# A change to a kernel

A Trainium2 kernel in raw Bass. Each change is traced through the code before it is run; then its result is given, and at the end why.

## The inputs

From the reference program:

~~~python
kernel_name = 'mk_flamingo_gated_d2_seqx_r4_1784e0'
~~~

The reference program's inputs, by name, type and shape:

~~~text
x: float32 [4, 512, 512]
itok_BxS_13_99985: int32 [4, 512]
ctx_2048: float32 [4, 512, 512]
g_xattn: float32 [2]
g_ffn: float32 [2]
L0_ffn_w_gate: float32 [2048, 512]
L0_ffn_w_up: float32 [2048, 512]
L0_ffn_w_down: float32 [512, 2048]
L1_xattn_gamma: float32 []
L1_ffn_gate_w: float32 [512, 64]
L1_ffn_bias: float32 [64]
L1_ffn_w_gate: float32 [64, 512, 192]
L1_ffn_w_up: float32 [64, 512, 192]
L1_ffn_w_down: float32 [64, 192, 512]
L1_ffn_ws_gate: float32 [512, 192]
L1_ffn_ws_up: float32 [512, 192]
L1_ffn_ws_down: float32 [192, 512]
~~~

## The kernel

This version passes the check below. Parts that the changes do not touch are left out, as marked.

~~~python
from contextlib import ExitStack, contextmanager
import numpy as np
import concourse.bass as bass
from concourse import mybir
F32 = mybir.dt.float32
BF16 = mybir.dt.bfloat16
FP8 = mybir.dt.float8e4
F32R = mybir.dt.float32r
I32 = mybir.dt.int32
I16 = mybir.dt.int16
ALU = mybir.AluOpType
ACT = mybir.ActivationFunctionType
AX = mybir.AxisListType
P = 128
D = 512
B, S = 4, 512
T = B * S
NT = T // P
KD = D // P
# ... lines 20 to 22 left out
SLOTS = NT + E0 - 1
# ... lines 24 to 36 left out
E1, TOPK, F1 = 64, 6, 192
GROUPS, TOPG = 8, 4
PERG = E1 // GROUPS
# ... lines 40 to 48 stand in the diff
    eng.wait_ge(sem, value)
def stand(eng):
    eng.nop(nofuse=True)
class Steps:
# ... lines 53 to 55 left out
    def link(self, ins, plain=False):
        ins.then_inc(self.sem, 1)
        self.fixed += 1
        self.eng.wait_ge(self.sem, self.fixed if self.turn is None else self.turn * self.per + self.fixed)
# ... lines 60 to 63 left out
    def loop(self, count, per):
        start = self.fixed
        with self.eng.Fori(0, count) as turn:
# ... lines 67 to 69 left out
        assert self.fixed - start == per, (self.fixed - start, per)
        self.fixed = start + count * per
def build(nc, x, ids, ctx, g_xattn, g_ffn, w_gate, w_up, w_down, gamma, gate_w, bias,
# ... lines 73 to 78 left out
    rows = nc.dram_tensor("rows", [ROWS, RW], F32, kind="Internal").ap()
    odd_sum = nc.dram_tensor("odd_sum", [ROWS, D], F32, kind="Internal").ap()
    with ExitStack() as st:
        def sb(name, shape, dt=F32):
            return st.enter_context(nc.sbuf_tensor(name, shape, dt))
        def sem(name):
            return st.enter_context(nc.semaphore(name))
# ... lines 86 to 93 left out
        SLAB = sb("SLAB", [P, 48 * 256])
        XNT = sb("XNT", [P, KD, T])
        ident = sb("ident", [P, P])
# ... lines 97 to 109 left out
        whole = [st.enter_context(nc.sbuf_tensor("ARENA", [P, ARENA_COLS], F32))]
        used = [0]
        def arena(cols, dt=F32):
            a = whole[0][:, used[0]:used[0] + cols]
            used[0] += cols
            assert used[0] <= whole[0].shape[1], used[0]
            return a if dt is F32 else a.bitcast(dt)
# ... lines 117 to 120 left out
        def bank(n, m=1):
            return PS[:, 512 * n:512 * (n + m)]
        x_in = sem("x_in")
        ids_in, g_in = sem("ids_in"), sem("g_in")
        c_in = [sem(f"c_in{b}") for b in range(B)]
# ... lines 126 to 131 left out
        h_in = [sem(f"h_in{r}") for r in range(5)]
        w_in = [sem(f"w_in{r}") for r in range(2)]
        h_stats, h_rstd, h_ready = sem("h_stats"), sem("h_rstd"), sem("h_ready")
# ... lines 135 to 141 left out
        used[0] = 0
# ... lines 143 to 206 left out
        yg_in = [sem(f"yg_in{r}") for r in range(4)]
# ... lines 208 to 214 left out
        used[0] = 0
# ... lines 216 to 257 left out
        stats3_ready, rstd3_ready, zero2_set, spare_stored, sw_in, bias_in = (
            sem(n) for n in ("stats3_ready", "rstd3_ready", "zero2_set", "spare_stored", "sw_in", "bias_in"))
        down_read = sem("down_read")
        (entered, ENTERED0), (x2_measured, X20) = (found, 1), (counted, 2)
        (halves_in, HALVES0), (queries_in, QUERIES0) = (w_in, 48 * NT // 2), (x_in, 16 * NT // 2)
        rstd2_ready, q_ready, s_done, max_ready, e_ready, rec_ready = (
            sem(n) for n in ("rstd2_ready", "q_ready", "s_done", "max_ready", "e_ready", "rec_ready"))
# ... lines 265 to 276 stand in the diff
        PT = [[xnt_flat[:, (2 * h + r) * 4 * D:(2 * h + r + 1) * 4 * D].rearrange("p (k d) -> p k d", k=KD) for r in range(2)]
              for h in range(2)]
        nmax = arena(8).rearrange("p (r h) -> p r h", h=2)
        esum = arena(8).rearrange("p (r h) -> p r h", h=2)
        rec = arena(8).rearrange("p (r h) -> p r h", h=2)
        zero2 = arena(RW)
        assert used[0] <= GSIL
        used[0] = GSIL
# ... lines 285 to 294 left out
        PW = 7
        EGU, ED = 4 * KD * F1, 3 * D
        x_flat = X[:, :, :].rearrange("p i d -> p (i d)")
        ct_flat = CT[:, :, :, :].rearrange("p b k s -> p (b k s)")
        spots = [(SLAB[:, 0:EGU], SLAB[:, EGU:EGU + ED]),
# ... lines 300 to 307 left out
        ew_down_v = ew_down.rearrange("(t n) f d -> t (n f) d", n=2).rearrange("t (p m) d -> p t (m d)", m=3)
        def hidden_product(pe, places, gate_up, part, rhs):
            for k in range(KD):
                for n in ((0,), (0, 1), (1,))[part]:
# ... lines 312 to 326 stand in the diff
            own.link(pool.tensor_scalar(rstd[:, four], mv[:, four, 1], EPS, None, ALU.add))
            pool.tensor_tensor(rstd[:, four], rstd[:, four], neg_half[:, 0:1].to_broadcast([P, 4]), ALU.pow).then_inc(rstd3_ready, 1)
        xn_ready, xn_turned, xnt_out = (sem(n) for n in ("xn_ready", "xn_turned", "xnt_out"))
# ... lines 330 to 336 left out
        x_stored, STORED0 = ids_in, 16
# ... lines 338 to 342 left out
        used[0] = 0
        scores_sb = arena(NE).rearrange("p (i e) -> p i e", e=E1)
        xnb = arena(8 * D).rearrange("p (r d) -> p r d", r=8)
        ROUTE = used[0]
# ... lines 347 to 350 left out
        SHARED = used[0]
# ... lines 352 to 356 left out
        flip = arena(CAP)
# ... lines 358 to 362 left out
        assert used[0] <= KEPT
# ... lines 364 to 367 left out
        both = ct_flat[0:CAP, T:T + 2 * E1].rearrange("p (h e) -> p h e", h=2)
        list_c = ct_flat[0:CAP, T + 2 * E1:T + 3 * E1]
# ... lines 370 to 372 left out
        half_lists = ct_flat[:, NE:NE + CAP]
        emp = ct_flat[0:CAP, T + 3 * E1:T + 5 * E1].rearrange("p (n e) -> p n e", n=2)
# ... lines 375 to 381 left out
            return 2 * g + m + 1
        TURN = (0, 1, 4, 5)
        def rest_of(a):
# ... lines 385 to 391 stand in the diff
            sem(n) for n in ("row_turned", "bt_out", "gu6_done", "sil6_ready", "h6_ready", "h6_turned", "ht6_out", "y6_done",
# ... lines 393 to 398 stand in the diff
        used[0] = 0
        ssil_l, ub_l, hs_l = arena(SW), arena(D // 2), arena(SW)
        odd_l = SLAB[:, 0:KD * D].rearrange("p (n d) -> p n d", n=KD)
# ... lines 402 to 415 stand in the diff
            return spots[t % PW][1].rearrange("p (m d) -> p m d", m=3)
        with nc.Block() as block:
            @block.sync
            def _(sp):
# ... lines 420 to 424 left out
                sp.dma_start(idi[0:NT, :], ids_v).then_inc(ids_in, 16)
                for b in range(B):
                    sp.dma_start(X[:, 4 * b:4 * b + 4, :], ctx_v[:, 4 * b:4 * b + 4, :]).then_inc(c_in[b], 16)
                load_w(0)
                sp.dma_start(gates[:, 0:2], g_xattn.rearrange("(a n) -> a n", a=1).to_broadcast([P, 2])).then_inc(g_in, 16)
                sp.dma_start(gates[:, 2:4], g_ffn.rearrange("(a n) -> a n", a=1).to_broadcast([P, 2])).then_inc(g_in, 16)
                sp.dma_start(gam[:, :], gamma.rearrange("(a n) -> a n", a=1).to_broadcast([P, 1])).then_inc(g_in, 16)
                sp.wait_ge(h_in[0], 16)
# ... lines 433 to 441 left out
                sp.dma_start(hn[:, 1, :], gain_v[:, 0, :]).then_inc(yg_in[0], 16)
                def turn_i(i, h):
                    sp.wait_ge(iq_ready, 2 * i + h + 1)
                    need(sp, down_done, i)
                    sp.wait_ge(halves_in[h], HALVES0 + 16 * i)
                    sp.dma_start_transpose(IT[:, HI * h:HI * (h + 1)].rearrange("p (k s) -> p k s", s=P),
                                           qi[:, i % 2, h, :]).then_inc(halves_in[h], 16)
# ... lines 449 to 469 left out
                sp.dma_start(gw, gate_w.rearrange("(p k) e -> p k e", k=KD)).then_inc(bias_in, 16)
                sp.dma_start(biasb, bias.rearrange("(a n) -> a n", a=1).to_broadcast([P, E1])).then_inc(bias_in, 16)
                sp.dma_start(wsgu[:, 0], sw_gate.rearrange("(p k) f -> p k f", k=KD)).then_inc(sw_in, 16)
                sp.dma_start(wsgu[:, 1], sw_up.rearrange("(p k) f -> p k f", k=KD)).then_inc(sw_in, 16)
                sp.dma_start(wsd[:, 0, :], sw_down[0:P, :]).then_inc(sw_in, 16)
                for h in range(2):
                    sp.dma_start(wsd[h * FR:(h + 1) * FR, 1, :], sw_down[P:F1, :]).then_inc(sw_in, 16)
                sp.wait_ge(zero2_set, 1)
                sp.dma_start(rows[T:ROWS, :], zero2[0:CAP, :]).then_inc(spare_stored, 16)
                sp.dma_start(out[T:ROWS, :], zero2[0:CAP, 0:D]).then_inc(spare_stored, 16)
                sp.dma_start(odd_sum[T:ROWS, :], zero2[0:CAP, 0:D]).then_inc(spare_stored, 16)
                sp.dma_start(odd_sum[NS * P:T, :].rearrange("(i p) d -> p i d", p=P),
                             zero2[:, 0:D].unsqueeze(1).to_broadcast([P, KD, D])).then_inc(spare_stored, 16)
                sp.wait_ge(spare_stored, 64)
# ... lines 484 to 490 left out
                load_pair(sp, 2)
                load_pair(sp, 3)
                sp.wait_ge(rw_ready, 2)
                sp.dma_start(rows_v[:, :, D:RW], selw).then_inc(rw_stored, 16)
                for i in range(NS):
                    sp.wait_ge(sh_ready, i + 1)
                    sp.dma_start(odd_v[:, i, :], sh[:, i % KD, :]).then_inc(sh_stored[i % KD], 16)
                    if i == 3:
                        sp.wait_ge(sgu_done, 2 * (GCH - 1))
                        load_pair(sp, 4)
                sp.wait_ge(idx_ready, 1)
# ... lines 502 to 510 stand in the diff
                sp.wait_ge(added[1], 16 * PAIRS)
                sp.dma_start(odd_l, odd_sum[NS * P:T, :].rearrange("(n p) d -> p n d", p=P)).then_inc(odd_in, 16)
# ... lines 513 to 516 left out
            def _(pool):
                own = steps(pool, "pool")
                own.link(pool.memset(ident[:, :], 0.0))
                own.link(pool.affine_select(out=ident[:, :], in_=ident[:, :], compare_op=ALU.not_equal, fill=1.0,
                                            base=0, pattern=[[-1, P]], channel_multiplier=1))
                own.link(pool.tensor_copy(ident_b[:, :], ident[:, :]))
# ... lines 523 to 535 left out
                def gather(j):
                    need(pool, h_turned, j - HR + 1)
                    pool.indirect_dma_start(hin[:, j % HR, :], None, x_rows,
                                            bass.IndirectOffsetOnAxis(ap=token[:, j:j + 1], axis=0)).then_inc(h_in[j % HR], 16)
                def deviation(j):
# ... lines 541 to 544 left out
                    pool.tensor_scalar(hrs[:, r, 1:2], hmv[:, r, 0:1], hrs[:, r, 0:1], -1.0, ALU.mult, ALU.mult).then_inc(h_rstd, 1)
# ... lines 546 to 580 left out
                for n, (low, high) in enumerate(PARTS[1:], 1):
                    pool.dma_start(X[:, low:high, :], gain_v[:, low:high, :], accum_op=ALU.add).then_inc(yg_in[n], 16)
# ... lines 583 to 611 left out
                def back_i(i, h, par):
                    pool.wait_ge(ic_ready, i * 2 + (h + 1))
                    if i >= 2:
                        pool.wait_ge(halves_in[h], HALVES0 + 16 * (i - 1))
# ... lines 616 to 656 left out
                for s in range(STEPS4):
# ... lines 658 to 660 left out
                    for h in range(2):
                        last = pool.tensor_tensor(prob[s % 4][:, h, :], prob[s % 4][:, h, :],
                                                  rec[:, s % 4, h:h + 1].to_broadcast([P, D]), ALU.mult)
# ... lines 664 to 674 left out
                pool.affine_select(out=flip, in_=flip, compare_op=ALU.not_equal, fill=1.0, base=1 - CAP,
                                   pattern=[[1, CAP]], channel_multiplier=1).then_inc(iota2_set, 1)
# ... lines 677 to 681 left out
                        cols = (slice(0, D), slice(D, SW))[m]
                        pool.tensor_tensor(hs[g % 2][:, cols], ssil[:, cols], ub[:, cols], ALU.mult).then_inc(hs_ready, 1)
                for g in range(GCH - 1):
# ... lines 685 to 691 stand in the diff
                    need(pool, added[e % 2], e // 2 * 16)
                    pool.wait_ge(o_ready, e + 1)
                    pool.indirect_dma_start((out, odd_sum)[e % 2], bass.IndirectOffsetOnAxis(ap=idx[0:CAP, e:e + 1], axis=0),
                                            ob[0:CAP, e % OR, :], None, compute_op=ALU.add).then_inc(added[e % 2], 16)
                pool.wait_ge(idx_ready, 1)
                pool.wait_ge(rw_stored, 16)
                for r in range(4):
                    pool.wait_ge(xn_stored[r], XN0 + 16 * NT // 8)
                for e in range(GR):
                    gather(e)
# ... lines 702 to 713 stand in the diff
                pool.wait_ge(merged, 16)
                pool.wait_ge(shared_stored, 16 * KD)
            @block.vector
            def _(dve):
                own = steps(dve, "dve")
                own.link(dve.memset(scan[:, :, 0:PAD, :], 0.0))
                dve.wait_ge(ids_in, 16)
# ... lines 721 to 735 left out
                while stride < NT:
                    own.link(dve.tensor_tensor(scan[:, 1 - a, PAD:], scan[:, a, PAD:], scan[:, a, PAD - stride:PAD + NT - stride], ALU.add))
# ... lines 738 to 740 left out
                own.link(dve.tensor_tensor(cmp, total.unsqueeze(2).to_broadcast([P, E0, NT]),
                                           cnt[:, 12:12 + NT].unsqueeze(1).to_broadcast([P, E0, NT]), ALU.is_gt))
                own.link(dve.tensor_reduce(cnt[:, 0:4], cmp, AX.X, ALU.add))
                own.link(dve.tensor_tensor(bases, cnt[:, 0:4].unsqueeze(1).to_broadcast([P, E0, E0]), lower, ALU.mult))
# ... lines 745 to 771 left out
                dve.scalar_tensor_tensor(out=token, in0=cnt[:, 64:64 + SLOTS], scalar=float(P), in1=bank(3)[:, 0:SLOTS],
                                         op0=ALU.mult, op1=ALU.add).then_inc(token_ready, 1)
# ... lines 774 to 778 left out
                dve.tensor_tensor(target, pads[:, 0, :], token, ALU.add).then_inc(target_ready, 1)
# ... lines 780 to 784 left out
                def scales(n):
# ... lines 786 to 789 left out
                    dve.tensor_scalar(winv[:, n % 4, :].bitcast(I16), wm[:, n % 4, :, 0].bitcast(I16), -1.0, float(254 << 7),
                                      ALU.mult, ALU.add).then_inc(winv_ready, 1)
                def push(n):
                    dve.wait_ge(ws_ready, n + 1)
                    dve.scalar_tensor_tensor(out=wu, in0=ws[:, n % 2, :], scalar=W_BASE, in1=wy[:, n % 2, :],
                                             op0=ALU.add, op1=ALU.add).then_inc(wu_ready, 1)
                def pull(n):
                    dve.wait_ge(wu_ready, n + 1)
                    dve.scalar_tensor_tensor(out=wc[:, n % 2, :], in0=ws[:, n % 2, :], scalar=W_BASE, in1=wu,
                                             op0=ALU.add, op1=ALU.subtract).then_inc(wc_ready, 1)
# ... lines 800 to 803 left out
                    dve.tensor_tensor(twos(wq[:, n % 2, :]), twos(wc[:, n % 2, :]),
                                      wm[:, n % 4].unsqueeze(2).to_broadcast([P, NB3, BLK // 2, 2]), ALU.mult).then_inc(wq_ready, 1)
                def twos(a):
                    return a.rearrange("p (b n two) -> p b n two", n=BLK // 2, two=2)
                def measure(j):
                    dve.wait_ge(h_in[j % HR], 16 * (j // HR) + 16)
# ... lines 810 to 845 left out
                def enter(i):
                    dve.wait_ge(yg_in[next(n for n, (low, high) in enumerate(PARTS) if low <= i < high)], 16)
# ... lines 848 to 879 left out
                def leave(i):
                    dve.wait_ge(down_done, i + 1)
                    dve.scalar_tensor_tensor(out=X[:, i, :], in0=bank(7), scalar=tgate[:, 5:6], in1=X[:, i, :],
                                             op0=ALU.mult, op1=ALU.add).then_inc(down_read, 1)
# ... lines 884 to 892 left out
                def first_tile():
                    dve.wait_ge(yg_in[0], 16)
# ... lines 895 to 934 left out
                def leave_v(i):
                    dve.wait_ge(pv_done, i + 1)
                    dve.scalar_tensor_tensor(out=X[:, i, :], in0=bank(VBANK), scalar=tgate[:, 4:5], in1=X[:, i, :],
                                             op0=ALU.mult, op1=ALU.add).then_inc(x_added, 1)
# ... lines 939 to 993 left out
                for g in range(1, GROUPS4):
                    if g == GROUPS4 - 2:
                        dve.wait_ge(p_turned, 2 * STEPS4)
                        dve.wait_ge(spare_stored, 64)
# ... lines 998 to 1029 left out
                dve.wait_ge(bias_in, 32)
# ... lines 1031 to 1035 left out
                def route(h):
                    first, count = NT // 2 * h, NT // 2
                    tiles = slice(first, first + count)
                    half = count * E1
# ... lines 1040 to 1075 left out
                def weights(h):
# ... lines 1077 to 1079 left out
                    own.link(dve.tensor_reduce(rsum[:, tiles], selw[:, tiles], AX.X, ALU.add))
# ... lines 1081 to 1088 left out
                for n in range(CAP // 8):
                    eight = half_lists[:, 8 * n:8 * n + 8]
                    if n == CAP // 8 - 1:
# ... lines 1092 to 1096 left out
                dve.tensor_copy(both, bank(7)[0:CAP, 0:2 * E1].rearrange("p (h e) -> p h e", h=2)).then_inc(list_ready, 1)
                dve.wait_ge(list_ready, 2)
                dve.wait_ge(list_turned, 2)
                own.link(dve.scalar_tensor_tensor(out=list_c, in0=both[:, 0, :], scalar=0.0, in1=bank(7)[0:CAP, 2 * E1:3 * E1],
                                                  op0=ALU.is_equal, op1=ALU.mult))
                own.link(dve.tensor_tensor(list_c, list_c, both[:, 0, :], ALU.add))
                dve.tensor_scalar(emp[:, 0, :], list_c, 0.0, None, ALU.is_equal)
                own.link(dve.tensor_scalar(emp[:, 1, :], list_c, -1.0, float(T), ALU.mult, ALU.add))
# ... lines 1105 to 1139 stand in the diff
                dve.wait_ge(ub_ready, 2 * GCH - 1)
                dve.tensor_tensor(hs_l[:, D:SW], ssil_l[:, D:SW], ub_l, ALU.mult).then_inc(hs_ready, 1)
                dve.wait_ge(even_in, EVEN0 + 16)
                dve.wait_ge(odd_in, 16)
                own.link(dve.tensor_tensor(odd_l, odd_l, even_l, ALU.add))
                for n in range(KD):
                    dve.wait_ge(sd_done, NS + n + 1)
                    dve.scalar_tensor_tensor(out=odd_l[:, n, :], in0=bank((2, 3, 4, 5)[n]), scalar=tgate[:, 3:4], in1=odd_l[:, n, :],
                                             op0=ALU.mult, op1=ALU.add).then_inc(sh_ready, 1)
            @block.tensor
            def _(pe):
                def turn_ctx(t):
                    pe.wait_ge(c_in[t // 4], 16)
                    need(pe, ct_out, t - 1)
                    for k in range(KD):
                        last = pe.transpose(bank(4 + t % 2)[:, k * P:(k + 1) * P], X[:, t, k * P:(k + 1) * P], ident[:, :])
# ... lines 1156 to 1158 left out
                pe.transpose(bank(0)[:, 0:NT], idf[0:NT, :], ident[0:NT, 0:NT]).then_inc(id_turned, 1)
# ... lines 1160 to 1238 left out
                def gate_up(i, c, par):
# ... lines 1240 to 1257 left out
                def down_half(i, h):
# ... lines 1259 to 1262 left out
                    else:
                        pe.wait_ge(halves_in[h], HALVES0 + 16 * (i + 1))
# ... lines 1265 to 1364 left out
                pe.wait_ge(bias_in, 32)
# ... lines 1366 to 1391 left out
                def turn_keys():
                    pe.wait_ge(key_ready, 2)
                    pe.wait_ge(score_ready, 2)
                    for n in range(NT // 2):
                        last = pe.transpose(bank(2, 2)[:, n * P:(n + 1) * P], keyt_flat[:, n * P:(n + 1) * P], ident[:, :])
                        if n % 4 == 3:
                            last.then_inc(key_turned, 1)
                def turn_halves():
                    pe.wait_ge(list_ready, 1)
                    pe.transpose(bank(7)[0:CAP, 0:2 * E1], half_lists, ident[:, :]).then_inc(list_turned, 1)
                def turn_around():
                    pe.wait_ge(list_ready, 2)
                    pe.matmul(bank(7)[0:CAP, 2 * E1:3 * E1], flip[0:CAP, :], both[:, 1, :], start=True, stop=True).then_inc(list_turned, 1)
                pe.wait_ge(sw_in, 80)
# ... lines 1406 to 1415 left out
                    shared_two(1, two)
                shared_two(2, 0)
                turn_halves()
# ... lines 1419 to 1488 stand in the diff
                own = steps(act, "act")
                for t in range(NT):
                    act.wait_ge(c_turned, t + 1)
                    act.activation(CT[:, t // 4, :, (t % 4) * P:(t % 4 + 1) * P],
                                   bank(4 + t % 2).rearrange("p (k s) -> p k s", k=KD), ACT.Copy).then_inc(ct_out, 1)
                def normal_h(j):
                    r = j % 4
                    act.wait_ge(h_rstd, j + 1)
                    act.activation(hin[:, j % HR, :], hin[:, j % HR, :], ACT.Identity, scale=hrs[:, r, 0:1], bias=hrs[:, r, 1:2]).then_inc(h_ready, 1)
                def ht(j):
                    act.wait_ge(h_turned, j + 1)
                    need(act, z_done, j - 1)
                    act.activation(hT[:, j % 2, :], bank(0), ACT.Copy).then_inc(ht_out, 1)
                def silu(j):
                    act.wait_ge(z_done, j + 1)
                    need(act, a_ready, j - 1)
                    act.activation(sil[:, j % 2, :], bank(2 + j % 2), ACT.Silu).then_inc(sil_ready, 1)
                def at(j):
                    act.wait_ge(a_turned, j + 1)
                    need(act, y_done, j - 1)
                    act.activation(aT[:, j % 2, :], bank(1), ACT.Copy).then_inc(at_out, 1)
                def y(j):
                    act.wait_ge(y_done, j + 1)
                    need(act, y_stored[j % 2], 16 * (j // 2))
                    act.activation(ysb[:, j % 2, :], bank(4 + j % 2), ACT.Copy, scale=tgate[:, 0:1]).then_inc(y_out, 1)
# ... lines 1514 to 1517 left out
                def weights(n):
# ... lines 1519 to 1524 left out
                    act.activation(WDT[:, 4 * (n // 4):4 * (n // 4) + 4, r * P:(r + 1) * P], src[:, 2], ACT.Copy, scale=-1.0).then_inc(wq_out, 1)
# ... lines 1526 to 1558 left out
                def qt(i, par):
                    act.wait_ge(qh_turned, i + 1)
                    need(act, gu_done, i * 4 - 4)
                    act.activation(QT[:, par, :], bank(5).bitcast(BF16)[:, 0:D], ACT.Copy).then_inc(qt_out, 1)
                def silu_g(i, c):
                    act.wait_ge(gu_done, i * 4 + (c + 1))
                    need(act, inter_ready, i * 4 + (c - 1))
                    act.activation(gsil[:, c % 2, :], bank(c % 2), ACT.Silu, scale=float(2 ** A_SHIFT)).then_inc(gsil_ready, 1)
                def it(i, h):
                    act.wait_ge(it_turned, h + 1)
                    need(act, down_done, i)
                    act.activation(IT[:, HI * h:HI * (h + 1)], bank(5 + h).bitcast(BF16), ACT.Copy).then_inc(it_out, 1)
# ... lines 1571 to 1574 left out
                def enter(i):
                    act.wait_ge(yg_in[next(n for n, (low, high) in enumerate(PARTS) if low <= i < high)], 16)
# ... lines 1577 to 1611 left out
                def pt0(s):
# ... lines 1613 to 1616 left out
                    act.activation(PT[0][i % 2][:, :, c * P:(c + 1) * P],
                                   bank(turned_bank(s, 0)).rearrange("p (k d) -> p k d", k=KD), ACT.Copy).then_inc(pt0_out, 1)
# ... lines 1619 to 1626 left out
                def columns_out(low, high):
                    for i in range(low, high):
                        g = i // 4
                        act.wait_ge(xn_turned, i + 1)
                        act.activation(XG[:, g, :, (i - 4 * g) * P:(i - 4 * g + 1) * P], bank(TURN[i % 4]).rearrange("p (k s) -> p k s", k=KD), ACT.Copy).then_inc(xnt_out, 1)
                def logits_out(t):
                    act.wait_ge(lg_done, t + 1)
                    act.activation(lgb[:, t, :], bank(2), ACT.Copy).then_inc(lg_out, 1)
# ... lines 1635 to 1645 left out
                def shared_hidden(g, m):
# ... lines 1647 to 1649 left out
                    if m == 0:
                        act.activation(ssil[:, 0:D], bank(0), ACT.Silu).then_inc(ssil_ready, 1)
                        act.activation(ub[:, 0:D], bank(1), ACT.Copy).then_inc(ub_ready, 1)
                    else:
                        for odd in range(2):
                            last = act.activation(rest_of(ssil)[odd * FR:(odd + 1) * FR], tiles_of(bank(6)[0:FR, :], odd), ACT.Silu)
                        last.then_inc(ssil_ready, 1)
                        for odd in range(2):
                            last = act.activation(rest_of(ub)[odd * FR:(odd + 1) * FR], tiles_of(bank(6)[FR:2 * FR, :], odd), ACT.Copy)
                        last.then_inc(ub_ready, 1)
                def shared_out(g):
                    for n in range(4):
# ... lines 1662 to 1664 left out
                        act.activation(sh[:, n, :], bank((4, 5, 2, 3)[n]), ACT.Copy, scale=tgate[:, 3:4]).then_inc(sh_ready, 1)
                def keys_out(h):
                    act.wait_ge(key_turned, h + 1)
                    act.activation(keys[:, h * D:(h + 1) * D], bank(2 + h), ACT.Copy).then_inc(key_out, 1)
# ... lines 1669 to 1676 left out
                shared_out(0)
                shared_hidden(2, 0)
                shared_hidden(2, 1)
# ... lines 1680 to 1699 stand in the diff
                for odd in range(2):
                    last = act.activation(rest_of(ssil_l)[odd * FR:(odd + 1) * FR], tiles_of(bank(6)[0:FR, :], odd), ACT.Silu)
                last.then_inc(ssil_ready, 1)
                for odd in range(2):
                    last = act.activation(ub_l.rearrange("p (q c) -> p q c", q=2)[odd * FR:(odd + 1) * FR],
                                          tiles_of(bank(6)[FR:2 * FR, :], odd), ACT.Copy)
# ... lines 1706 to 1722 left out
~~~

## The check

Each version is built for the chip and then run in the instruction-level simulator with its race detector on. The run must end, and the outputs must be finite and agree with the reference within bounds. A version can fail by a data race, a semaphore race, a deadlock, NaN or inf, wrong values, a read of memory that it has not written, or a refusal by the build. The simulator fills memory that was never written with NaN and refuses most reads of bytes that still belong to an earlier tile.

## Change 1, to the kernel above

~~~diff
--- before.py
+++ after.py
@@ -40,9 +40,10 @@
 CAP = 2 * (2 * 256 * TOPK // E1)
 ROUTE_SCALE = 2.5
 FR = F1 - P
-ARENA_COLS = 14 * 1024
+ARENA_COLS = 15 * 1024 + 384
 ROWS = T + CAP
 RW = D + E1
+QW = P // 4
 def need(eng, sem, value):
     if isinstance(value, int) and value <= 0:
         return
@@ -265,12 +266,13 @@
         p_ready, p_turned, pt0_out, pt1_out = (sem(n) for n in ("p_ready", "p_turned", "pt0_out", "pt1_out"))
         pv_done, x_added, x3_ready = (sem(n) for n in ("pv_done", "x_added", "x3_ready"))
         ew_in = [(sem(f"ew_in{r}"), 0) for r in range(4)] + [(c_in[r], 16) for r in range(1, 4)]
+        ed_in = [(yg_in[r], 16) for r in range(4)] + [(h_in[r], 64) for r in range(3)]
         KEPT = ARENA_COLS - (2 * KD * F1 + 2 * D + KD * E1 + E1)
         used[0] = KEPT
+        gw = arena(KD * E1).rearrange("p (k e) -> p k e", k=KD)
+        biasb = arena(E1)
         wsgu = arena(2 * KD * F1).rearrange("p (n k f) -> p n k f", n=2, k=KD)
         wsd = arena(2 * D).rearrange("p (m d) -> p m d", m=2)
-        gw = arena(KD * E1).rearrange("p (k e) -> p k e", k=KD)
-        biasb = arena(E1)
         used[0] = 0
         qn = arena(2 * D).rearrange("p (r d) -> p r d", r=2)
         prob = [arena(2 * D).rearrange("p (h d) -> p h d", h=2)]
@@ -312,15 +314,21 @@
                     cols, dst = (slice(P, F1), places[part][n * FR:(n + 1) * FR]) if part == 1 else (slice(0, P), places[part])
                     last = pe.matmul(dst, gate_up[:, n, k, cols], rhs(k), start=(k == 0), stop=(k == KD - 1))
             return last
-        def load_pair(sp, t, read=None, used_up=None):
-            gate_up, down = spots[t % PW]
+        def tiles_until(e):
+            return 3 * (e // 4) + (1, 2, 3, 3)[e % 4]
+        def load_gate_up(sp, t, read=None):
             for n in range(2):
-                need(sp, read, 2 * (t - PW) + n + 1)
+                if t >= PW:
+                    sp.wait_ge(read, tiles_until(2 * (t - PW) + n))
                 for g, view in enumerate((ew_gate_v, ew_up_v)):
-                    dst = gate_up[:, KD * F1 * (2 * n + g):KD * F1 * (2 * n + g + 1)]
+                    dst = spots[t % PW][0][:, KD * F1 * (2 * n + g):KD * F1 * (2 * n + g + 1)]
                     sp.dma_start(dst, view[:, 2 * t + n, :]).then_inc(ew_in[t % PW][0], 16)
+        def load_down(sp, t, used_up=None):
             need(sp, used_up, t - PW + 1)
-            sp.dma_start(down, ew_down_v[:, t, :]).then_inc(ew_in[t % PW][0], 16)
+            sp.dma_start(spots[t % PW][1], ew_down_v[:, t, :]).then_inc(ed_in[t % PW][0], 16)
+        def load_pair(sp, t):
+            load_gate_up(sp, t)
+            load_down(sp, t)
         def row_deviations(pool, own, g):
             four = slice(4 * g, 4 * g + 4)
             pool.wait_ge(stats3_ready, g + 1)
@@ -385,7 +393,9 @@
             return a[:, D:SW].rearrange("p (q c) -> p q c", q=2)
         def tiles_of(a, odd):
             return a.rearrange("p (q two c) -> p q two c", q=2, two=2)[:, :, odd, :]
-        GR, OR, PAIRS = 8, 6, E1 // 2
+        GR, OR, PAIRS, QUADS = 8, 6, E1 // 2, E1 // 4
+        TILES = 3 * QUADS
+        RBANK, HBANK = (0, 1, 6, 7), (3, 0, 1)
         g_in6 = [sem(f"gathered{r}") for r in range(GR)]
         added = [sem("even_added"), sem("odd_added")]
         row_turned, bt_out, gu6_done, sil6_ready, h6_ready, h6_turned, ht6_out, y6_done, o_ready, merged = (
@@ -393,6 +403,7 @@
                              "o_ready", "merged"))
         odd_in, shared_stored = sem("odd_in"), sem("shared_stored")
         even_in, EVEN0 = g_in, 48
+        weight_kept, KEPT0 = h_rstd, SLOTS
         used[0] = 0
         xg = arena(GR * RW).rearrange("p (r d) -> p r d", r=GR)
         assert used[0] <= ROUTE
@@ -402,14 +413,13 @@
         even_l = SLAB[:, KD * D:2 * KD * D].rearrange("p (n d) -> p n d", n=KD)
         assert used[0] <= ROUTE
         used[0] = ROUTE
-        bT = arena(2 * KD * CAP).rearrange("p (r k c) -> p r k c", r=2, k=KD)
+        bT = arena(KD * 4 * CAP).rearrange("p (k c) -> p k c", k=KD)
         sg = arena(2 * F1).rearrange("p (r f) -> p r f", r=2)
-        h6 = arena(4 * F1).rearrange("p (r n f) -> p r n f", r=2, n=2)
-        assert used[0] <= SHARED
-        used[0] = SHARED
-        hT6 = arena(2 * 3 * CAP).rearrange("p (r m c) -> p r m c", r=2, m=3)
+        h6 = arena(3 * F1).rearrange("p (r f) -> p r f", r=3)
+        hT6 = arena(2 * 3 * 4 * CAP).rearrange("p (r m c) -> p r m c", r=2, m=3)
         ob = arena(OR * D).rearrange("p (r d) -> p r d", r=OR)
-        assert used[0] <= KEPT
+        row_weight = arena(E1)
+        assert used[0] <= KEPT + KD * E1 + E1
         def gate_up_of(e):
             return spots[e // 2 % PW][0][:, 2 * KD * F1 * (e % 2):2 * KD * F1 * (e % 2 + 1)].rearrange("p (n k f) -> p n k f", n=2, k=KD)
         def down_of(t):
@@ -502,9 +512,16 @@
                 sp.wait_ge(rw_stored, 16)
                 sp.wait_ge(sd_done, NS)
                 sp.wait_ge(g_in6[GR - 1], 16)
-                for t in range(5, PAIRS):
-                    load_pair(sp, t, gu6_done, y6_done)
-                sp.wait_ge(gu6_done, 2 * (PAIRS // PW * PW) + 2)
+                for t in range(5, PW):
+                    load_pair(sp, t)
+                for t in range(PW, PAIRS + 2, 2):
+                    for n in (t, t + 1):
+                        if n < PAIRS:
+                            load_gate_up(sp, n, gu6_done)
+                    for n in (t - 2, t - 1):
+                        if PW <= n < PAIRS:
+                            load_down(sp, n, y6_done)
+                sp.wait_ge(gu6_done, tiles_until(2 * (PAIRS // PW * PW) + 1))
                 sp.wait_ge(y6_done, PAIRS // PW * PW + 1)
                 sp.wait_ge(added[0], 16 * PAIRS)
                 sp.dma_start(even_l, out[NS * P:T, :].rearrange("(n p) d -> p n d", p=P)).then_inc(even_in, 16)
@@ -685,7 +702,8 @@
                     shared_product(g)
                 def gather(e):
                     need(pool, row_turned, e - GR + 1)
-                    need(pool, h6_ready, e - GR + 1)
+                    if e >= GR:
+                        pool.wait_ge(weight_kept, KEPT0 + e - GR + 1)
                     pool.indirect_dma_start(xg[0:CAP, e % GR, :], None, rows,
                                             bass.IndirectOffsetOnAxis(ap=idx[0:CAP, e:e + 1], axis=0)).then_inc(g_in6[e % GR], 16)
                 def add(e):
@@ -702,12 +720,12 @@
                 pool.wait_ge(x_stored, STORED0 + 16 * NT // 2)
                 for r in range(KD):
                     pool.wait_ge(sh_stored[r], 16 * NS // KD)
-                for e in range(GR, GR + 2):
+                for e in range(GR, 2 * GR):
                     gather(e)
                 for e in range(E1):
                     add(e)
-                    if e + GR + 2 < E1:
-                        gather(e + GR + 2)
+                    if e + 2 * GR < E1:
+                        gather(e + 2 * GR)
                 for n in range(2):
                     pool.wait_ge(added[n], 16 * PAIRS)
                 pool.dma_start(out[0:NS * P, :], odd_sum[0:NS * P, :], accum_op=ALU.add, max_dma_last_dim=4 * 4 * D).then_inc(merged, 16)
@@ -1105,35 +1123,36 @@
                 own.link(dve.scalar_tensor_tensor(out=emp[:, 0, :], in0=emp[:, 0, :], scalar=rowf[0:CAP, 0:1],
                                                   in1=emp[:, 1, :], op0=ALU.mult, op1=ALU.add))
                 dve.tensor_copy(idx[0:CAP, :], emp[:, 0, :]).then_inc(idx_ready, 1)
-                def hidden(e):
-                    t = e // 2
-                    dve.wait_ge(sil6_ready, e + 1)
-                    if e % 2 == 0:
-                        need(dve, h6_turned, t - 1)
-                    dve.scalar_tensor_tensor(out=h6[0:CAP, t % 2, e % 2, :], in0=bank(2 + e % 2)[0:CAP, F1:2 * F1],
-                                             scalar=xg[0:CAP, e % GR, D + e:D + e + 1], in1=sg[0:CAP, e % 2, :],
-                                             op0=ALU.mult, op1=ALU.mult).then_inc(h6_ready, 1)
-                def hidden_columns(t):
-                    dve.wait_ge(h6_turned, t + 1)
-                    need(dve, y6_done, t - 1)
-                    dve.tensor_copy(hT6[:, t % 2].rearrange("p m c -> p (m c)"), bank(6 + t % 2)[:, 0:3 * CAP]).then_inc(ht6_out, 1)
+                def hidden(g):
+                    dve.wait_ge(sil6_ready, g + 1)
+                    need(dve, h6_turned, g - 2)
+                    dve.tensor_tensor(h6[:, g % 3, :], bank(2 + g % 2)[:, F1:2 * F1], sg[:, g % 2, :], ALU.mult).then_inc(h6_ready, 1)
+                def hidden_columns(g):
+                    q, j = g // 3, g % 3
+                    dve.wait_ge(h6_turned, g + 1)
+                    need(dve, y6_done, 2 * q - 2)
+                    dve.tensor_copy(hT6[:, q % 2, :, P * j:P * (j + 1)],
+                                    bank(HBANK[j])[:, 0:3 * P].rearrange("p (m c) -> p m c", m=3)).then_inc(ht6_out, 1)
                 def result(e):
                     dve.wait_ge(y6_done, e // 2 + 1)
                     need(dve, added[e % 2], ((e - OR) // 2 + 1) * 16)
-                    dve.tensor_copy(ob[0:CAP, e % OR, :], bank(4 + e % 2)[0:CAP, :]).then_inc(o_ready, 1)
-                hidden(0)
-                hidden(1)
+                    dve.tensor_scalar(ob[0:CAP, e % OR, :], bank(4 + 2 * (e // 2 % 2) + e % 2)[0:CAP, :],
+                                      row_weight[0:CAP, e:e + 1], None, ALU.mult).then_inc(o_ready, 1)
                 for r in range(KD):
                     dve.wait_ge(sh_stored[r], 16 * NS // KD)
                 dve.wait_ge(sd_done, NS)
-                for t in range(PAIRS):
-                    if t + 1 < PAIRS:
-                        hidden(2 * t + 2)
-                    hidden_columns(t)
-                    if t + 1 < PAIRS:
-                        hidden(2 * t + 3)
-                    result(2 * t)
-                    result(2 * t + 1)
+                for q in range(QUADS):
+                    for g in range(3 * q, 3 * q + 3):
+                        hidden(g)
+                    for g in range(3 * q, 3 * q + 3):
+                        hidden_columns(g)
+                    if q:
+                        dve.wait_ge(weight_kept, KEPT0 + 4 * q)
+                        for e in range(4 * q - 4, 4 * q):
+                            result(e)
+                dve.wait_ge(weight_kept, KEPT0 + E1)
+                for e in range(E1 - 4, E1):
+                    result(e)
                 dve.wait_ge(ssil_ready, up_count(GCH - 1, 0))
                 dve.tensor_tensor(hs_l[:, 0:D], ssil_l[:, 0:D], bank(1), ALU.mult).then_inc(hs_ready, 1)
                 dve.wait_ge(ssil_ready, up_count(GCH - 1, 1))
@@ -1419,70 +1438,83 @@
                 pe.wait_ge(iota2_set, 2)
                 turn_around()
                 shared_two(2, 1)
-                def turn_rows(e, k):
-                    if k == 0:
+                def turn_rows(q):
+                    for e in range(4 * q, 4 * q + 4):
                         pe.wait_ge(g_in6[e % GR], 16 * (e // GR) + 16)
-                        need(pe, bt_out, e - 1)
-                    last = pe.transpose(bank(e % 2)[:, k * CAP:(k + 1) * CAP], xg[0:CAP, e % GR, k:D:KD], ident[0:CAP, 0:CAP])
-                    if k == KD - 1:
+                        if e % 4 < 2:
+                            need(pe, ht6_out, 3 * q - 4 + e % 4)
+                        else:
+                            need(pe, o_ready, 4 * q - 8)
+                        for k in range(KD):
+                            last = pe.transpose(bank(RBANK[e % 4])[:, k * CAP:(k + 1) * CAP], xg[0:CAP, e % GR, k:D:KD], ident[0:CAP, 0:CAP])
                         last.then_inc(row_turned, 1)
-                def turn_h6(t, m):
-                    if m == 0:
-                        pe.wait_ge(h6_ready, 2 * t + 2)
-                        need(pe, ht6_out, t - 1)
-                    last = pe.transpose(bank(6 + t % 2)[:, m * CAP:(m + 1) * CAP], h6[0:CAP, t % 2, :, m:F1:3], ident[0:CAP, 0:CAP])
-                    if m == 2:
-                        last.then_inc(h6_turned, 1)
-                def gate_up6(e, turned=None, hidden_of=None):
-                    pe.wait_ge(bt_out, e + 1)
-                    landed, behind = ew_in[e // 2 % PW]
-                    pe.wait_ge(landed, behind + 80 * (e // 2 // PW + 1))
-                    need(pe, h6_ready, e - 1)
-                    if e < 2:
+                def turn_h6(g):
+                    q, j = g // 3, g % 3
+                    pe.wait_ge(h6_ready, g + 1)
+                    if j == 0:
+                        pe.wait_ge(h6_ready, g + 2)
+                    elif q + 1 < QUADS:
+                        pe.wait_ge(bt_out, 4 * q + 4 + j)
+                    for m in range(3):
+                        last = pe.transpose(bank(HBANK[j])[:, m * P:(m + 1) * P],
+                                            h6[:, g % 3, m:F1:3].unsqueeze(1).to_broadcast([P, 2, F1 // 3]), ident[:, :])
+                    last.then_inc(h6_turned, 1)
+                def landed(of, t, count, behind=0):
+                    pe.wait_ge(of, behind + count * (t // PW + 1))
+                def gate_up6(g):
+                    q, j = g // 3, g % 3
+                    pe.wait_ge(bt_out, 4 * q + 2 + j)
+                    for t in ((2 * q,), (2 * q, 2 * q + 1), (2 * q + 1,))[j]:
+                        landed(ew_in[t % PW][0], t, 64, ew_in[t % PW][1])
+                    need(pe, h6_ready, g - 1)
+                    if j == 1:
+                        need(pe, ht6_out, 3 * q - 2)
+                    if g < 2:
                         pe.wait_ge(sh_ready, NS)
                     for k in range(KD):
-                        last = pe.matmul(bank(2 + e % 2)[0:CAP, 0:2 * F1].rearrange("p (n f) -> p n f", n=2), bT[:, e % 2, k, :],
-                                         gate_up_of(e)[:, :, k, :], start=(k == 0), stop=(k == KD - 1))
-                        if k == KD - 1:
-                            last.then_inc(gu6_done, 1)
-                        if hidden_of is not None and k < 3:
-                            turn_h6(hidden_of, k)
-                        if turned is not None:
-                            turn_rows(turned, k)
+                        for b in range(4):
+                            last = pe.matmul(bank(2 + g % 2)[QW * b:QW * (b + 1), 0:2 * F1].rearrange("p (n f) -> p n f", n=2),
+                                             bT[:, k, P * j + QW * b:P * j + QW * (b + 1)],
+                                             gate_up_of(4 * q + (4 * j + b) // 3)[:, :, k, :], start=(k == 0), stop=(k == KD - 1))
+                    last.then_inc(gu6_done, 1)
                 def down6(t):
-                    pe.wait_ge(ht6_out, t + 1)
-                    need(pe, o_ready, 2 * t)
+                    q = t // 2
+                    pe.wait_ge(ht6_out, 3 * q + 2 + t % 2)
+                    landed(ed_in[t % PW][0], t, 16, ed_in[t % PW][1])
+                    need(pe, o_ready, 2 * t - 2)
+                    if t % 2 and q + 2 < QUADS:
+                        pe.wait_ge(bt_out, 4 * q + 12)
                     if t == 0:
                         pe.wait_ge(sh_ready, NS)
                     for m in range(3):
                         for n in range(2):
                             half = slice(n * DH, n * DH + DH)
-                            last = pe.matmul(bank(4 + n)[0:CAP, :], hT6[half, t % 2, m, :], down_of(t)[half, m, :],
+                            of = CAP * (2 * (t % 2) + n)
+                            last = pe.matmul(bank(4 + 2 * (t % 2) + n)[0:CAP, :], hT6[half, q % 2, m, of:of + CAP], down_of(t)[half, m, :],
                                              start=(m == 0), stop=(m == 2))
                     last.then_inc(y6_done, 1)
                 pe.wait_ge(ub_ready, up_count(GCH - 2, 0))
                 for n in range(2):
                     pe.matmul(bank(0), ident[:, :], XG[:, GCH - 1, 0, :], start=True, stop=True)
-                for e in range(2):
-                    for k in range(KD):
-                        turn_rows(e, k)
-                gate_up6(0, 2)
-                gate_up6(1, 3)
-                for t in range(PAIRS):
-                    if t + 1 < PAIRS:
-                        gate_up6(2 * t + 2, 2 * t + 4 if t + 2 < PAIRS else None)
-                        gate_up6(2 * t + 3, 2 * t + 5 if t + 2 < PAIRS else None, t)
-                    else:
-                        for m in range(3):
-                            turn_h6(t, m)
-                    down6(t)
-                pe.wait_ge(bt_out, E1)
+                turn_rows(0)
+                for q in range(QUADS):
+                    for g in range(3 * q, 3 * q + 3):
+                        gate_up6(g)
+                    if q + 1 < QUADS:
+                        turn_rows(q + 1)
+                    for g in range(3 * q, 3 * q + 3):
+                        turn_h6(g)
+                    if q:
+                        down6(2 * q - 2)
+                        down6(2 * q - 1)
+                down6(PAIRS - 2)
+                down6(PAIRS - 1)
+                pe.wait_ge(ht6_out, TILES)
                 shared_up(GCH - 1, 0)
-                pe.wait_ge(ht6_out, PAIRS)
+                pe.wait_ge(o_ready, E1)
                 shared_up(GCH - 1, 1)
-                pe.wait_ge(h6_ready, E1)
+                pe.wait_ge(h6_ready, TILES)
                 shared_down(GCH - 1, 0, (2, 3), hs_l)
-                pe.wait_ge(o_ready, E1)
                 shared_down(GCH - 1, 1, (4, 5), hs_l)
             @block.scalar
             def _(act):
@@ -1680,20 +1712,29 @@
                 shared_out(1)
                 shared_out(2)
                 def bt(e):
+                    q, i = e // 4, e % 4
                     act.wait_ge(row_turned, e + 1)
-                    need(act, gu6_done, e - 1)
-                    act.activation(bT[:, e % 2].rearrange("p k c -> p (k c)"), bank(e % 2)[:, 0:KD * CAP], ACT.Copy).then_inc(bt_out, 1)
-                def silu6(e):
-                    act.wait_ge(gu6_done, e + 1)
-                    need(act, h6_ready, e - 1)
-                    act.activation(sg[0:CAP, e % 2, :], bank(2 + e % 2)[0:CAP, 0:F1], ACT.Silu).then_inc(sil6_ready, 1)
-                bt(0)
-                bt(1)
-                for e in range(E1):
-                    silu6(e)
-                    if e + 2 < E1:
-                        bt(e + 2)
-                act.wait_ge(h6_ready, E1)
+                    need(act, gu6_done, 3 * q)
+                    act.activation(bT[:, :, CAP * i:CAP * (i + 1)], bank(RBANK[i])[:, 0:KD * CAP].rearrange("p (k c) -> p k c", k=KD),
+                                   ACT.Copy).then_inc(bt_out, 1)
+                def keep_weights(q):
+                    for e in range(4 * q, 4 * q + 4):
+                        act.activation(row_weight[0:CAP, e:e + 1], xg[0:CAP, e % GR, D + e:D + e + 1], ACT.Copy).then_inc(weight_kept, 1)
+                def silu6(g):
+                    act.wait_ge(gu6_done, g + 1)
+                    need(act, h6_ready, g - 1)
+                    act.activation(sg[:, g % 2, :], bank(2 + g % 2)[:, 0:F1], ACT.Silu).then_inc(sil6_ready, 1)
+                for e in range(4):
+                    bt(e)
+                keep_weights(0)
+                for q in range(QUADS):
+                    for g in range(3 * q, 3 * q + 3):
+                        silu6(g)
+                    if q + 1 < QUADS:
+                        for e in range(4 * q + 4, 4 * q + 8):
+                            bt(e)
+                        keep_weights(q + 1)
+                act.wait_ge(h6_ready, TILES)
                 act.wait_ge(sgu_done, up_count(GCH - 1, 0))
                 act.activation(ssil_l[:, 0:D], bank(0), ACT.Silu).then_inc(ssil_ready, 1)
                 act.wait_ge(sgu_done, up_count(GCH - 1, 1))
~~~

### Trace

1. Hunks in order.
- Constants: `ARENA_COLS` 14336 to 15744, new `QW` = 32.
- Semaphores: `ed_in` over `yg_in`/`h_in`; `gw`/`biasb` now come before `wsgu`/`wsd` above `KEPT`.
- Loads: `load_pair` splits into `load_gate_up` (count `tiles_until`) and `load_down`.
- Names: `RBANK` = (0,1,6,7), `HBANK` = (3,0,1), `TILES` = 48, `weight_kept` on `h_rstd` from 19.
- Arena: new `bT`, `sg`, `h6`, `hT6`, `ob`, `row_weight`.
- SP: reordered loads of pairs 5 to 31.
- Pool: gathers run 16 ahead and wait on `weight_kept`.
- DVE: `hidden`, `hidden_columns` per 128-row tile; `result` scales by `row_weight`.
- PE: `turn_rows`, `turn_h6`, `gate_up6`, `down6` by quads; banks 0 to 7.
- ACT: `bt` per expert, `keep_weights`, `silu6` per tile.

2. Shapes. `CAP` = 2·(3072//64) = 96, so four experts make 384 rows, or three tiles of 128. Block b of tile j belongs to expert (4j+b)//3: tile 0 gives 0,0,0,1; tile 1 gives 1,1,2,2; tile 2 gives 2,3,3,3. Each block writes partitions 32b to 32b+31, a legal column-tile start. The Trainium skill's PSUM page says `first_mm` clears per bank × quadrant, so the four interleaved groups in one bank do not clear one another. This part holds.

3. Arena sums in columns. `ROUTE` = 1024+4096 = 5120 and `xg` is 4608. After `ROUTE`: 1536+384+576+2304+3072+64 = 7936, ending at 13056. `KEPT` = 15744−2880 = 12864, and the bound is 12864+320 = 13184. The overlap falls on `gw` alone, which belongs to routing; `wsgu` starts at 13184. The arena grows by 5632 bytes. The other buffers are partly left out, so the total cannot be formed.

4. Does anything write over shared-expert buffers too early? The old asserts put 768+384+768 = 1920 columns below `SHARED`. The new `bT`+`sg` are 1920, so both ACT buffers stay below it. `h6`, `hT6` and `ob` are DVE writes, and the waits on `sh_stored` and `sd_done` now stand ahead of `hidden`. `row_weight` at 12992 lies above the old `KEPT`-bounded buffers. Closed.

5. Borrowed counts. `SLOTS` is 16+4−1 = 19 if `E0` is 4, as `cnt[:, 0:4]` shows. With five `h_in` semaphores, r = 0,1,2 get four gathers each, or 64, matching `ed_in`. `h_rstd` gets one increment per slot, so `KEPT0` = 19 fits. The four gate/up DMAs per pair give 64. `keep_weights` follows `bt`, which waited on `row_turned`, so the gather has landed; `gather(e)` waits for both readers of its slot. These close.

6. Banks 0, 1, 6, 7. `turn_rows(q+1)` on bank 0 needs `ht6_out` 3(q+1)−4 = 3q−1, the count after `hidden_columns(3q-2)`: right. Bank 1 needs 3q: right. For banks 6 and 7 it waits on `o_ready` 4q−4, the results of pair 2q−3: right. `turn_h6` j = 1, 2 wait on `bt_out` 4q+5, 4q+6, and `down6(2q-1)` on 4q+8: right. At q = 15 no rows are turned, but `turn_h6(46)` waits on `h6_ready` 47, and the DVE runs `hidden(46)` behind `hidden_columns(44)` in its strict FIFO. Closed.

7. Initial use of bank 6 by `turn_rows(0)`: could ACT still read shared tile (2,1)? The gathers come behind `shared_product(2)` on Pool, whose product consumes `ub`, though its waits are left out. No failure is taken from there.

8. Bank 3 has two uses: `bank(2 + g % 2)` for odd g, and `HBANK[0]` = 3. Is each direction guarded for every q? For q = 0, tiles 0,1,2 go to banks 2,3,2. `turn_h6(0)` writes bank 3 after `pe.wait_ge(h6_ready, g + 2)` = 2, meaning `hidden(1)` has read it. Good. For q = 2, tiles 6,7,8 also go to 2,3,2, and `gate_up6(7)` with j = 1 has `need(pe, ht6_out, 3 * q - 2)` = 4, meaning `hidden_columns(3)` has read bank 3. Even quads close.

9. Odd quads. For q = 1 the tiles are 3,4,5 in banks 3,2,3. `gate_up6(3)` has j = 0, so the `if j == 1` wait is skipped. Its waits are `bt_out` 6, the weights of pair 2, and `need(pe, h6_ready, g - 1)` = 2. The previous bank 3 contents came from `turn_h6(0)`, read by
`dve.tensor_copy(hT6[:, q % 2, :, P * j:P * (j + 1)], bank(HBANK[j])[:, 0:3 * P]...)` in `hidden_columns(0)`, which raises `ht6_out` to 1. Does any other wait imply that 1? PE runs `turn_rows(1)` (`ht6_out` −1 and 0, skipped by `need`), then `turn_h6(0)`, `turn_h6(1)`, `turn_h6(2)`. Those need `h6_ready` at most 3, and `hidden(2)` precedes `hidden_columns(0)` on DVE. They also need `bt_out` 5 and 6, which ACT raises after `silu6(2)`, without DVE's copy. No `down6` is issued at q = 0. Nothing orders the copy before `gate_up6(3)`, which writes columns 0 to 383 of bank 3, exactly the bytes being read.

10. The other direction at q = 1. `turn_h6(3)` has j = 0 and waits on `h6_ready` 4 and 5, which cover tiles 3 and 4. Tile 5 also lies in bank 3, and its readers are `silu6(5)` and `hidden(5)`, giving `h6_ready` 6. `turn_rows(2)` in between waits on gathers, `ht6_out` 2 and 3, and `o_ready` 0; none covers tile 5. So the transposes may overwrite tile 5 before it is read. The same holds at q = 3 (tiles 9, 10, 11 in 3, 2, 3), and at q = 15 (45, 46, 47), where `turn_h6(45)` waits on 47 while `hidden(47)` gives 48.

11. Could the order come by accident? Elapsed PE time is not a wait. The PSUM page says a TensorE write and a VectorE read in one bank × quadrant collide, the hardware does not arbitrate, and any address in that bank × quadrant counts. Both pairs cover all 128 partitions.

12. Remaining places. `h6` slot g%3 waits on `h6_turned` g−2. `hT6` waits on `y6_done` 2q−2, matching `down6(2q-3)`. `tiles_until` gives 1,2,3,3, the last tile of each expert. SP loads gate/up of 9 and 10 after quad 1's products, and down 7, 8 after `y6_done` 1, 2; no cycle appears. The duplicated columns in `turn_h6` put f = 3p+m on both 64-partition halves, matching `ew_down_v`.

13. Weighing. Step 9 is met first and is unordered on every schedule; step 10 follows in the same quad. Values might survive or break, but the detector sees unordered PE and DVE accesses to bank 3 at the second quad. The forecast is a data race on PSUM bank 3. A lesser possibility is a space refusal that cannot be summed.

Verdict before the run: it fails with a data race (chance of passing: 5 in 100).

### Result

The version was refused by the build.

~~~text
AssertionError: matmul: the stationary operand (lhsT) lowers to [[15744, 128], [0, 2], [3, 64]], which must be a [K, M] pattern with exactly one free dimension (got 3 dims including the partition dim); slice or rearrange lhsT so its free dims merge (the compiler back end: "RHS AP can only have one free dimension")
  line 1761, in kernel: build(nc, *args)
  line 1168, in build: @block.tensor
  line 1506, in _: turn_h6(g)
  line 1459, in turn_h6: last = pe.transpose(bank(HBANK[j])[:, m * P:(m + 1) * P],
~~~

## Trying a fix

The message names `turn_h6`. Its stationary operand lowers to [[15744, 128], [0, 2], [3, 64]]: 128 partitions at the new `ARENA_COLS` pitch, then the repeat of `to_broadcast([P, 2, F1 // 3])` and the step of `m:F1:3`. Steps 0 and 3 cannot merge, and one free dimension is allowed. The change set this off. `down6` needs the transposed rows on both partition halves, so a repair must fill both. Two products of the plain slice with `ident`, into partitions 0 to 63 and 64 to 127, do that with the partition offsets `hidden_product` uses. The other new stationary operands (`turn_rows`, `gate_up6`, `down6`) have one free dimension. The refusal hid the faults of steps 9 and 10: bank 3 lacks both waits in odd quads, so those counts are mended too.

~~~diff
--- before.py
+++ after.py
@@ -1453,10 +1453,11 @@
                     pe.wait_ge(h6_ready, g + 1)
                     if j == 0:
-                        pe.wait_ge(h6_ready, g + 2)
+                        pe.wait_ge(h6_ready, g + 3)
                     elif q + 1 < QUADS:
                         pe.wait_ge(bt_out, 4 * q + 4 + j)
                     for m in range(3):
-                        last = pe.transpose(bank(HBANK[j])[:, m * P:(m + 1) * P],
-                                            h6[:, g % 3, m:F1:3].unsqueeze(1).to_broadcast([P, 2, F1 // 3]), ident[:, :])
+                        for n in range(2):
+                            last = pe.matmul(bank(HBANK[j])[n * FR:(n + 1) * FR, m * P:(m + 1) * P],
+                                             h6[:, g % 3, m:F1:3], ident[:, :], start=True, stop=True)
                     last.then_inc(h6_turned, 1)
                 def landed(of, t, count, behind=0):
@@ -1468,6 +1469,5 @@
                         landed(ew_in[t % PW][0], t, 64, ew_in[t % PW][1])
                     need(pe, h6_ready, g - 1)
-                    if j == 1:
-                        need(pe, ht6_out, 3 * q - 2)
+                    need(pe, ht6_out, 3 * q - 2)
                     if g < 2:
                         pe.wait_ge(sh_ready, NS)
~~~

Each operand now has 64 columns in one free dimension, and both halves receive the same values. The wait for `ht6_out` 3q-2 names a copy whose transposes were issued a quad earlier; `h6_ready` g+3 names `hidden(3q+2)`, which stands ahead of `hidden_columns(3q)`. Neither closes a cycle, and the largest count is 48. The risk is another fault behind the refusal: the SBUF total, or buffers and counts in left-out lines, such as the first use of bank 6. Chance of passing: 66 in 100.

The patched version stopped with an error in the simulator.

~~~text
RuntimeError: Attempt to update semaphore #153 yg_in1 but it's being used by a software dma
~~~

### A second try, on top of the first

The run got past the build into the simulator, so the refusal is gone and a fault that it hid now shows; the bank 3 waits are not yet proved. Pool's `pool.dma_start(X[:, low:high, :], ...)` increments `yg_in[n]`, a software DMA, and change 1's `ed_in` gives `yg_in[1]` to SP's `load_down`. `h_in` has the same slip: Pool's `indirect_dma_start` in `gather(j)` increments it. So step 5 checked the counts but not the kind of DMA. A repair can count the down weights on semaphores SP owns. `ew_in` is such a set, with 64 + 16 = 80 per round; new semaphores might exhaust the supply. A partial count cannot tell the five DMAs apart, so `gate_up6` must wait for 80, and `down6` is then covered by PE's own earlier wait.

~~~diff
--- before.py
+++ after.py
@@ -267,5 +267,4 @@
         pv_done, x_added, x3_ready = (sem(n) for n in ("pv_done", "x_added", "x3_ready"))
         ew_in = [(sem(f"ew_in{r}"), 0) for r in range(4)] + [(c_in[r], 16) for r in range(1, 4)]
-        ed_in = [(yg_in[r], 16) for r in range(4)] + [(h_in[r], 64) for r in range(3)]
         KEPT = ARENA_COLS - (2 * KD * F1 + 2 * D + KD * E1 + E1)
         used[0] = KEPT
@@ -326,5 +325,5 @@
         def load_down(sp, t, used_up=None):
             need(sp, used_up, t - PW + 1)
-            sp.dma_start(spots[t % PW][1], ew_down_v[:, t, :]).then_inc(ed_in[t % PW][0], 16)
+            sp.dma_start(spots[t % PW][1], ew_down_v[:, t, :]).then_inc(ew_in[t % PW][0], 16)
         def load_pair(sp, t):
             load_gate_up(sp, t)
@@ -1467,5 +1466,5 @@
                     pe.wait_ge(bt_out, 4 * q + 2 + j)
                     for t in ((2 * q,), (2 * q, 2 * q + 1), (2 * q + 1,))[j]:
-                        landed(ew_in[t % PW][0], t, 64, ew_in[t % PW][1])
+                        landed(ew_in[t % PW][0], t, 80, ew_in[t % PW][1])
                     need(pe, h6_ready, g - 1)
                     need(pe, ht6_out, 3 * q - 2)
@@ -1481,5 +1480,4 @@
                     q = t // 2
                     pe.wait_ge(ht6_out, 3 * q + 2 + t % 2)
-                    landed(ed_in[t % PW][0], t, 16, ed_in[t % PW][1])
                     need(pe, o_ready, 2 * t - 2)
                     if t % 2 and q + 2 < QUADS:
~~~

All seven semaphores now carry SP loads only, with the round count of 80 used before the change. The new risk is a cycle: a gate product now also waits for its pair's down weights. `load_down` of pair t waits for `y6_done` t-6 and stands behind gate loads up to pair t+3, which need tiles of pair t-4; both come in earlier quads. Next-round increments follow PE's wait. Left-out buffers and the bank 6 start remain possible faults. Chance of passing: 73 in 100.

The patched version passed the check.

The pass confirms the patched version under the check; it was not run on a chip. The patch cures the refused operand and the software-DMA clash, but no run tested the bank 3 waits alone. In even quads `g + 3`, and at j = 0 the `ht6_out` wait, order more than bank 3 needs. The transposes become products with `ident`, and the separate count for down weights is given up: gate products wait for these too.

## Why change 1 failed

The deciding rule, exactly one free dimension for the stationary operand, comes from the first message. Before the change, `h6[0:CAP, t % 2, :, m:F1:3]` had a real dimension of step `F1` = 192, which merged into [3, 128].

The second rule comes from the simulator, which stopped at an update to a semaphore that a software DMA uses. The printed lines that mix two kinds of DMA on `yg_in[1]` are Pool's accumulating `dma_start` and SP's `load_down`. Before the change, `load_pair` counted gate, up and down weights on `ew_in`, which SP's loads alone increment in the printed lines, its borrowed `c_in` entries included. Matching counts do not make a semaphore fit to borrow.

On a chip. The build refuses this version, so no program exists and nothing reaches a chip.

The trace in hindsight. Step 12 stopped short. It checked what `turn_h6` computes ("The duplicated columns in `turn_h6` put f = 3p+m on both 64-partition halves") but did not write out the operand's steps and counts. Comparing the removed view of `h6` with the new one would have exposed the change. Step 13 then forecast the data race as the outcome, though a build refusal precedes any schedule.

Step 5 closed `ed_in` on its totals alone. Asking which engine issues each earlier DMA on `yg_in` and `h_in` would have led to Pool's `dma_start` and `indirect_dma_start`.

Steps 8 to 10 hold on the printed lines: `gate_up6(3)` and `turn_h6(3)` lack waits for bank 3. No run reported that race. The patched version adds both waits, so its pass does not show what the check would have said without them.

To carry over. When a change feeds a broadcast or strided view to a transpose or matmul as the stationary operand, write out its steps and counts and check that the free dimensions merge into one. When it borrows a semaphore, check which kind of DMA already increments it, as well as the count.
